# A change to a kernel

A Trainium2 kernel in raw Bass. Each change is traced through the code before it is run; then its result is given, and at the end why.

## The inputs

From the reference program:

~~~python
kernel_name = 'mk_adj_preln_d2_adj_r2_b6dfd7'
~~~

The reference program's inputs, by name, type and shape:

~~~text
x: float32 [32, 256, 128]
adj: float32 [32, 256, 256]
nodemask: float32 [32, 256]
L0_gnn_weight: float32 [5, 128, 128]
L0_gnn_w_ih: float32 [384, 128]
L0_gnn_w_hh: float32 [384, 128]
L0_gnn_b_ih: float32 [384]
L0_gnn_b_hh: float32 [384]
L1_gnn_weight: float32 [128, 128]
L1_gnn_bias: float32 [128]
~~~

## The kernel

This version passes the check below. Parts that the changes do not touch are left out, as marked.

~~~python
import concourse.bass as bass
from concourse import mybir
from contextlib import ExitStack
def build(nc, x, adj, nodemask, w_msg, w_ih, w_hh, b_ih, b_hh, w_conv, b_conv, out):
    F32 = mybir.dt.float32
    F32R = mybir.dt.float32r
    ALU = mybir.AluOpType
    ACT = mybir.ActivationFunctionType
    AX = mybir.AxisListType
    B, N, D = x.shape
    L = w_msg.shape[0]
    P = 128
    K = N // P
    GB = 2
    T = GB * K
    COLS = T * P
    CH = 4
    ROUNDS = B // (GB * CH)
    STEPS = L * CH
    LAST = (L - 1) * CH
    ALL = STEPS * ROUNDS
    EPS = 1e-5
    NQ = 3
    x_v = x.rearrange("b n d -> (b n) d").rearrange("(g t p) d -> g p t d", t=T, p=P)
    out_v = out.rearrange("b n d -> (b n) d").rearrange("(g t p) d -> g p t d", t=T, p=P)
    adj_v = adj.rearrange("b n j -> (b n) j").rearrange("(g t p) j -> g p t j", t=T, p=P)
    ctx = ExitStack()
    with ctx:
        def sb(name, shape, dt=F32):
            return ctx.enter_context(nc.sbuf_tensor(name, shape, dt))
        def per_chain(name, shape, dt=F32, n=CH):
            return [sb(f"{name}{i}", shape, dt) for i in range(n)]
        def bank(name):
            return ctx.enter_context(nc.psum_tensor(name, [P, COLS], F32))
        def sem(name):
            return ctx.enter_context(nc.semaphore(name))
# ... lines 37 to 42 stand in the diff
        small_cols = sb("small_cols", [P, n_mask_rows + 2 * NQ])
        mask_cols = small_cols[:, 0:n_mask_rows]
        b_ih_cols = small_cols[:, n_mask_rows:n_mask_rows + NQ]
        b_hh_cols = small_cols[:, n_mask_rows + NQ:n_mask_rows + 2 * NQ]
        b_rz = sb("b_rz", [P, 2])
        b_out = sb("b_out", [P, T, P])
        u_hi = sb("u_hi", [P, L, NQ * P], F32R)
        u_lo = sb("u_lo", [P, L, NQ * P], F32R)
        v_hi = sb("v_hi", [P, NQ * P], F32R)
        v_lo = sb("v_lo", [P, NQ * P], F32R)
        c_hi = sb("c_hi", [P, P], F32R)
        c_lo = sb("c_lo", [P, P], F32R)
        h = per_chain("h", [P, COLS])
        h_hi = per_chain("h_hi", [P, COLS], F32R)
        h_lo = per_chain("h_lo", [P, COLS], F32R)
        h_end_all = sb("h_end_all", [P, CH * COLS])
        h_end = [h_end_all[:, c * COLS:(c + 1) * COLS] for c in range(CH)]
        n_hi = per_chain("n_hi", [P, T, P], F32R)
        n_lo = per_chain("n_lo", [P, T, P], F32R)
        edge = per_chain("edge", [P, T, N], F32R)
        h0 = per_chain("h0", [P, T, P])
        adj_a = per_chain("adj_a", [P, T, N], n=2)
        adj_b = per_chain("adj_b", [P, T, N])
        x2 = per_chain("x2", [P, T, P])
        h2_all = sb("h2_all", [P, 2 * COLS])
        h2 = [h2_all[:, i * COLS:(i + 1) * COLS].rearrange("p (t d) -> p t d", t=T) for i in range(2)]
        h2_hi = per_chain("h2_hi", [P, T, P], F32R)
        h2_lo = per_chain("h2_lo", [P, T, P], F32R)
        at_hi = per_chain("at_hi", [P, GB, K, N], F32R)
        at_lo = per_chain("at_lo", [P, GB, K, N], F32R)
        g_hi, g_lo = ([a[c][:, 0, :, :].rearrange("p k n -> p (k n)") for c in range(CH)] for a in (at_hi, at_lo))
# ... lines 74 to 79 left out
        p_hi = per_chain("p_hi", [P, COLS], F32R, n=2)
        p_lo = per_chain("p_lo", [P, COLS], F32R, n=2)
        r_g = per_chain("r_g", [P, COLS], n=2)
        z_g = per_chain("z_g", [P, COLS], n=2)
        cand = per_chain("cand", [P, COLS], n=2)
        zh = per_chain("zh", [P, COLS], n=2)
        st1 = per_chain("st1", [P, T, 6])
        st2 = per_chain("st2", [P, T, 6])
        mv1 = per_chain("mv1", [P, 2, T])
        mv2 = per_chain("mv2", [P, 3, T])
# ... lines 90 to 95 stand in the diff
        in_a1 = [sem(f"in_a1_{c}") for c in range(CH)]
        in_x2 = [sem(f"in_x2_{c}") for c in range(CH)]
        in_a2 = [sem(f"in_a2_{c}") for c in range(CH)]
        stored = [sem(f"stored_{c}") for c in range(CH)]
        in_w, in_msg, in_small, in_bias = sem("in_w"), sem("in_msg"), sem("in_small"), sem("in_bias")
        t_ready, p_ready, r_ready, z_ready, gates_ready = (
            sem(n) for n in ("t_ready", "p_ready", "r_ready", "z_ready", "gates_ready"))
        hend_t, adj_t, g_ready, y_ready = (sem(n) for n in ("hend_t", "adj_t", "g_ready", "y_ready"))
        t_hi, p_split_hi, r_done, z_done, n_done = (
# ... lines 105 to 138 stand in the diff
                return 0 <= self.least + d and self.most + d < ROUNDS
            def value(self, per_round, count):
                if isinstance(self.r, int):
                    return self.r * per_round + count
                assert self.least * per_round + count > 0, (per_round, count)
                if per_round not in self.base:
                    self.base[per_round] = self.eng.snap(self.r * per_round)
                key = per_round, count
                if key not in self.counts:
                    self.counts = {key: self.eng.snap(self.base[per_round] + count)}
                return self.counts[key]
            def wait(self, s, per_round, count):
# ... lines 151 to 156 stand in the diff
            with eng.Fori(1, ROUNDS - 1) as r:
                body(Round(eng, r, 1, ROUNDS - 2))
            body(Round(eng, ROUNDS - 1))
            body(Round(eng, ROUNDS))
        block = ctx.enter_context(nc.Block())
        @block.sync
        def _(sp):
# ... lines 164 to 172 left out
            def body(q):
                r = q.r
                if q.group(+1):
                    for c in range(CH):
                        q.wait(h_first, CH, c + 1)
                        sp.dma_start(h0[c][:], x_v[(r + 1) * CH + c]).then_inc(in_x1[c], 16)
                    for c in range(2):
                        q.wait(edge_done, CH, CH + c - 1)
                        sp.dma_start(adj_a[c][:], adj_v[(r + 1) * CH + c]).then_inc(in_a1[c], 16)
                if q.least == -1:
                    sp.dma_start(w_conv_f[:], w_conv).then_inc(in_bias, 16)
                    for t in range(T):
                        sp.dma_start(b_out[:, t, :],
                                     b_conv.rearrange("(o d) -> o d", o=1).broadcast_to((P, P))).then_inc(in_bias, 16)
                if q.group(0):
                    for c in range(CH):
                        q.wait(at_lo_done, GB * CH, -GB * CH + GB * (c + 1))
                        sp.dma_start(adj_b[c][:], adj_v[r * CH + c]).then_inc(in_a2[c], 16)
                if q.group(+1):
                    for c in range(2, CH):
                        q.wait(edge_done, CH, CH + c - 1)
                        sp.dma_start(adj_a[c - 2][:], adj_v[(r + 1) * CH + c]).then_inc(in_a1[c], 16)
                for c in range(CH + 1):
                    if q.group(-1) and c < CH:
                        q.wait(out_done, CH, -CH + c + 1)
                        sp.dma_start(out_v[(r - 1) * CH + c], x2[c][:]).then_inc(stored[c], 16)
                    if q.group(0) and c > 0:
                        q.wait(stored[c - 1], 16, 0)
                        sp.dma_start(x2[c - 1][:], x_v[r * CH + c - 1]).then_inc(in_x2[c - 1], 16)
            rounds(sp, body)
            for c in range(CH):
                sp.wait_ge(stored[c], 16 * ROUNDS)
        @block.tensor
        def _(pe):
# ... lines 207 to 210 left out
            for i in range(NQ):
                last = nc.tensor.transpose(ps_z[:, i * P:(i + 1) * P], w_hh_rows[:, i, :], ident[:])
            last.then_inc(wt_ready, 1)
            pe.wait_ge(in_msg, 16)
            for l in range(L):
                ps = ps_in if l < 4 else ps_p
                last = nc.tensor.transpose(ps[:, l % 4 * P:(l % 4 + 1) * P], w_msg_rows[:, l, :], ident[:])
            last.then_inc(wt_ready, 1)
# ... lines 219 to 228 left out
            def mm3(o, w_hi, w_lo, m_hi, m_lo, start, stop):
                nc.tensor.matmul(o, w_hi, m_hi, start=start, stop=False)
                nc.tensor.matmul(o, w_hi, m_lo, start=False, stop=False)
                return nc.tensor.matmul(o, w_lo, m_hi, start=False, stop=stop)
# ... lines 233 to 235 left out
            def gate_m(o, i, l, k, start):
                w = slice(i * P, (i + 1) * P)
                return mm3(o[:], u_hi[:, l, w], u_lo[:, l, w], p_hi[k % 2][:], p_lo[k % 2][:], start, True)
            def hn_and_r(q, k):
                l, c = k // CH, k % CH
                if l:
                    q.wait(h_hi_done, LAST, k - CH + 1)
                    q.wait(h_lo_done, LAST, k - CH + 1)
# ... lines 244 to 249 left out
                gate_h(ps_r, 0, c, False)
                q.wait(p_split_hi, STEPS, k + 1)
                q.wait(p_split_lo, STEPS, k + 1)
                gate_m(ps_r, 0, l, k, False).then_inc(r_ready, 1)
            def z_and_in(q, k):
                l, c = k // CH, k % CH
                q.wait(z_done, STEPS, k)
                gate_h(ps_z, 1, c, False)
                gate_m(ps_z, 1, l, k, False).then_inc(z_ready, 1)
                q.wait(cand_done, STEPS, k)
                gate_m(ps_in, 2, l, k, True).then_inc(gates_ready, 1)
            def aggregate(q, k):
                c = k % CH
                if k % STEPS < CH:
# ... lines 264 to 266 left out
                    q.wait(edge_done, CH, e)
# ... lines 268 to 270 left out
                q.wait(p_split_hi, STEPS, k)
                q.wait(p_split_lo, STEPS, k)
                for b in range(GB):
                    for i in range(K):
                        t = b * K + i
                        o = ps_p[:, b * N:(b + 1) * N]
                        nc.tensor.matmul(o, n_hi[c][:, t, :], edge[c][:, t, :], start=(i == 0), stop=False)
                        last = nc.tensor.matmul(o, n_lo[c][:, t, :], edge[c][:, t, :],
                                                start=False, stop=(i == K - 1))
                last.then_inc(p_ready, 1)
            def transposes(q, k):
                c = k % CH
                if k % STEPS < CH:
                    q.wait(h0_done, CH, k // STEPS * CH + c + 1)
                else:
                    q.wait(h_done, STEPS, k - CH + 1)
                q.wait(t_hi, STEPS, k)
                q.wait(t_lo, STEPS, k)
                for t in range(T):
# ... lines 290 to 344 stand in the diff
            pe.wait_ge(wt_act, 3)
            pe.wait_ge(wt_dve, 5)
            def body(q):
                for k in range(STEPS):
                    if q.step(k):
# ... lines 350 to 359 stand in the diff
        @block.scalar
        def _(act):
            act.wait_ge(wt_ready, 1)
            nc.scalar.activation(v_hi[:], ps_z[:, 0:NQ * P], ACT.Copy).then_inc(wt_act, 1)
            act.wait_ge(wt_ready, 2)
            nc.scalar.activation(w_msg_t[:, 0:COLS], ps_in[:], ACT.Copy)
            nc.scalar.activation(w_msg_t[:, COLS:L * P], ps_p[:, 0:L * P - COLS], ACT.Copy).then_inc(wt_act, 1)
            for l in range(L):
                act.wait_ge(u_ready, l + 1)
                nc.scalar.activation(u_hi[:, l, :], ps_hn[l % 2][:, 0:NQ * P], ACT.Copy).then_inc(u_hi_done, 1)
            act.wait_ge(in_bias, 16 * (1 + T))
            nc.scalar.activation(c_hi[:], w_conv_f[:], ACT.Copy).then_inc(wt_act, 1)
# ... lines 372 to 394 stand in the diff
                    if q.step(k + 1):
                        q.wait(t_ready, STEPS, k + 2)
                        if (k + 1) % STEPS < CH:
                            q.wait(gates_ready, STEPS, k + 2 - CH)
                            hi(h_hi[c_next][:], ps_t[:]).then_inc(t_hi, 1)
                        else:
                            q.wait(p_ready, STEPS, k + 2 - CH)
                            hi(n_hi[c_next][:].rearrange("p t d -> p (t d)"), ps_t[:]).then_inc(t_hi, 1)
                    if q.step(k - 1):
                        q.wait(cand_done, STEPS, k)
                        nc.scalar.activation(cand[(k - 1) % 2][:], cand[(k - 1) % 2][:], ACT.Tanh,
                                             bias=b_ih_cols[:, 2:3]).then_inc(n_done, 1)
                    if q.step(k):
                        q.wait(r_ready, STEPS, k + 1)
# ... lines 409 to 414 stand in the diff
                        hi(h_hi[(k - 1) % CH][:], h[(k - 1) % CH][:]).then_inc(h_hi_done, 1)
                    if q.step(k + 2) and (k + 2) % STEPS < CH:
                        c = (k + 2) % CH
# ... lines 418 to 442 stand in the diff
            dve.wait_ge(wt_ready, 1)
            nc.vector.tensor_copy(w_ih_t, ps_r[:, 0:NQ * P]).then_inc(wt_dve, 1)
            dve.wait_ge(wt_act, 1)
            nc.vector.tensor_tensor(v_lo[:], ps_z[:, 0:NQ * P], v_hi[:].bitcast(F32),
                                    ALU.subtract).then_inc(wt_dve, 1)
            dve.wait_ge(wt_ready, 3)
            nc.vector.tensor_copy(small_cols[:], ps_t[:, 0:n_mask_rows + 2 * NQ]).then_inc(wt_dve, 1)
            dve.wait_ge(wt_dve, 3)
            nc.vector.tensor_tensor(b_rz[:], b_ih_cols[:, 0:2], b_hh_cols[:, 0:2], ALU.add).then_inc(wt_dve, 1)
            for l in range(L):
                dve.wait_ge(u_hi_done, l + 1)
                nc.vector.tensor_tensor(u_lo[:, l, :], ps_hn[l % 2][:, 0:NQ * P], u_hi[:, l, :].bitcast(F32),
                                        ALU.subtract).then_inc(u_lo_done, 1)
            dve.wait_ge(wt_act, 3)
            nc.vector.tensor_tensor(c_lo[:], w_conv_f[:], c_hi[:].bitcast(F32), ALU.subtract).then_inc(wt_dve, 1)
            def lo(dst, src, part):
                return nc.vector.tensor_tensor(dst, src, part.bitcast(F32), ALU.subtract)
            def statistics(q, src, st, mv, st_done, mv_done, count):
                for t in range(T):
                    last = nc.vector.bn_stats(st[:, t, :], src[:, t, :])
                last.then_inc(st_done, 1)
                q.wait(st_done, CH, count)
                nc.vector.memset(spare[:], 0.0)
# ... lines 466 to 537 stand in the diff
                            lo(h_lo[c_next][:], ps_t[:], h_hi[c_next][:]).then_inc(t_lo, 1)
                        else:
                            lo(n_lo[c_next][:].rearrange("p t d -> p (t d)"), ps_t[:],
                               n_hi[c_next][:].rearrange("p t d -> p (t d)")).then_inc(t_lo, 1)
                    if q.step(k - 1):
                        i = (k - 1) % 2
                        q.wait(n_done, STEPS, k)
                        nc.vector.scalar_tensor_tensor(cand[i][:], z_g[i][:], 1.0, cand[i][:],
                                                       ALU.subtract, ALU.mult).then_inc(zn_done, 1)
                        q.wait(zn_done, STEPS, k)
                        q.wait(zh_done, STEPS, k)
                        dst = h[c_last] if (k - 1) % STEPS < LAST else h_end[c_last]
                        nc.vector.tensor_tensor(dst[:], zh[i][:], cand[i][:], ALU.subtract).then_inc(h_done, 1)
                    if q.step(k):
# ... lines 552 to 591 stand in the diff
                    if q.step(k + 1) and (k + 1) % STEPS < CH:
                        q.wait(t_lo, STEPS, k + 2)
                        nc.gpsimd.tensor_tensor(h[c_next][:], h_hi[c_next][:].bitcast(F32),
                                                h_lo[c_next][:].bitcast(F32), ALU.add).then_inc(h_first, 1)
                    if q.step(k - 1) and (k - 1) % STEPS < LAST:
                        q.wait(h_hi_done, LAST, k)
                        nc.gpsimd.tensor_tensor(h_lo[c_last][:], h[c_last][:], h_hi[c_last][:].bitcast(F32),
                                                ALU.subtract).then_inc(h_lo_done, 1)
                    if q.step(k + 2) and (k + 2) % STEPS < CH:
                        c = (k + 2) % CH
# ... lines 602 to 637 stand in the diff
def kernel(**inputs):
    import numpy as _np
    import concourse.bacc as _bacc
    from concourse import mybir as _mybir
    from concourse.bass_utils import run_bass_kernel_spmd as _run
    nc = _bacc.Bacc("TRN2", target_bir_lowering=False, num_devices=1)
    arrays, args = {}, []
    for name in _INS:
        a = _np.ascontiguousarray(inputs[name])
        arrays[f"in_{name}"] = a
        args.append(nc.dram_tensor(f"in_{name}", a.shape, _mybir.dt.from_np(a.dtype), kind="ExternalInput").ap())
    shape = inputs["x"].shape
    out = nc.dram_tensor("out", shape, _mybir.dt.from_np(_np.dtype("float32")), kind="ExternalOutput").ap()
    build(nc, *args, out)
    return _run(nc, [arrays], core_ids=[0]).results[0]["out"]
~~~

## The check

Each version is built for the chip and then run in the instruction-level simulator with its race detector on. The run must end, and the outputs must be finite and agree with the reference within bounds. A version can fail by a data race, a semaphore race, a deadlock, NaN or inf, wrong values, a read of memory that it has not written, or a refusal by the build. The simulator fills memory that was never written with NaN and refuses most reads of bytes that still belong to an earlier tile.

## Change 1, to the kernel above

~~~diff
--- before.py
+++ after.py
@@ -37,6 +37,7 @@
         ident = sb("ident", [P, P])
         minus_half = sb("minus_half", [P, 2 * T])
         eps = sb("eps", [P, 2 * T])
+        zero = sb("zero", [P, T])
         w_conv_f = sb("w_conv_f", [P, P])
         n_mask_rows = B * K
         small_rows = sb("small_rows", [n_mask_rows + 2 * NQ, P])
@@ -90,6 +91,8 @@
         spare = sb("spare", [P, 1])
         inv1 = per_chain("inv1", [P, T])
         inv2 = per_chain("inv2", [P, 2 * T])
+        shift1 = per_chain("shift1", [P, T])
+        shift2 = per_chain("shift2", [P, T])
         ps_hn = [bank("ps_hn0"), bank("ps_hn1")]
         ps_r, ps_z, ps_in, ps_p, ps_t, ps_x = (bank(n) for n in ("ps_r", "ps_z", "ps_in", "ps_p", "ps_t", "ps_x"))
         in_x1 = [sem(f"in_x1_{c}") for c in range(CH)]
@@ -105,34 +108,81 @@
             sem(n) for n in ("t_hi", "p_split_hi", "r_done", "z_done", "n_done"))
         h_hi_done = sem("h_hi_done")
         n_hi_first = sem("n_hi_first")
+        h0_done, ln2_done, adj_summed = sem("h0_done"), sem("ln2_done"), sem("adj_summed")
         h2_hi_done, at_hi_done, g_hi_done, y_done = (
             sem(n) for n in ("h2_hi_done", "at_hi_done", "g_hi_done", "y_done"))
         t_lo, p_split_lo, rhn_done, cand_done, zn_done, h_done = (
             sem(n) for n in ("t_lo", "p_split_lo", "rhn_done", "cand_done", "zn_done", "h_done"))
-        st1_done, mv1_done, ln1_done, h0_done, edge_done = (
-            sem(n) for n in ("st1_done", "mv1_done", "ln1_done", "h0_done", "edge_done"))
-        adj_summed = sem("adj_summed")
-        x2_done, st2_done, mv2_done, ln2_done, h2_done, at_lo_done, g_lo_done = (
-            sem(n) for n in ("x2_done", "st2_done", "mv2_done", "ln2_done", "h2_done", "at_lo_done", "g_lo_done"))
+        st1_done, mv1_done, edge_done = (
+            sem(n) for n in ("st1_done", "mv1_done", "edge_done"))
+        x2_done, st2_done, mv2_done, h2_done, at_lo_done, g_lo_done = (
+            sem(n) for n in ("x2_done", "st2_done", "mv2_done", "h2_done", "at_lo_done", "g_lo_done"))
         zh_done = sem("zh_done")
         h_lo_done = sem("h_lo_done")
         h_first, n_lo_first, ve1_done, inv1_done, ve2_done, inv2_done, x3_done, h2_lo_done, out_done = (
             sem(n) for n in ("h_first", "n_lo_first", "ve1_done", "inv1_done", "ve2_done", "inv2_done",
                              "x3_done", "h2_lo_done", "out_done"))
+        mi1_done, shift1_done, mi2_done, shift2_done = (
+            sem(n) for n in ("mi1_done", "shift1_done", "mi2_done", "shift2_done"))
         ident0, ident_done, const_done = sem("ident0"), sem("ident_done"), sem("const_done")
         wt_ready, wt_act, wt_dve, u_ready, u_hi_done, u_lo_done = (
             sem(n) for n in ("wt_ready", "wt_act", "wt_dve", "u_ready", "u_hi_done", "u_lo_done"))
-        SECOND = ([("h", c, 0) for c in range(CH)] + [("a", c, b) for c in range(CH) for b in range(GB)]
-                  + [("g", 0, 0), ("g", 1, 0), ("y", 0, 0), ("g", 2, 0), ("y", 1, 0), ("g", 3, 0), ("y", 2, 0),
-                     ("y", 3, 0)])
-        assert len(SECOND) == STEPS
-        SUM_ADJ, NORM2_STATS, NORM2, SPLIT_H2, ADD_BIAS = 0, 4, 7, 8, 11
-        NORM1_STATS, NORM1, EDGES = 11, 14, 16
+        def slots(at, d):
+            out = {}
+            for c, k in enumerate(at):
+                out.setdefault(k, []).append((c, d))
+            return out
+        def joined(*parts):
+            out = {}
+            for part in parts:
+                for k, work in part.items():
+                    out.setdefault(k, []).extend(work)
+            return out
+        CONV = {k: [(p[0], int(p[1]), int(p[2]), -1)] for k, p in enumerate(
+            "h00 a00 h10 a01 h20 a10 h30 a11 a20 a21 a30 a31 g00 g10 y00 g20 y10 g30 y20 y30".split())}
+        def products(text):
+            out = {}
+            for word in text.split():
+                k, p = word.split(":")
+                out.setdefault(int(k), []).append((p[0], int(p[1]), int(p[2]), 0 if p.endswith("'") else -1))
+            return out
+        CONV_LAST_MID = products("1:a00 2:a10 3:a11 4:a21 5:a30 9:g10 11:g20 13:g30 "
+                                 "14:a00' 15:a01' 16:a11' 17:a21' 18:a31'")
+        CONV_LAST = products("0:h00 1:a01 2:h10 3:a20 4:h20 5:a31 6:h30 7:g00 9:y00 11:y10 13:y20 14:y30 "
+                             "15:a10' 16:a20' 17:a30' 18:h00' 19:h10'")
+        CONV_END = products("0:h20 1:h30 2:g00 3:g10 4:y00 5:g20 6:y10 7:g30 8:y20 9:y30")
+        STEADY = dict(
+            conv=CONV, conv_mid={}, banks=[ps_x],
+            sum_adj=slots([0, 1, 2, 4], -1), stats2=slots([2, 4, 6, 8], -1), norm2=slots([3, 5, 7, 9], -1),
+            scale2=slots([5, 7, 9, 11], -1), split2=slots([6, 8, 10, 12], -1), bias=slots([5, 7, 9, 11], -1),
+            stats1=slots([12, 14, 15, 17], 1), norm1=slots([13, 15, 16, 18], 1), edges=slots([16, 17, 18, 19], 1))
+        START = dict(STEADY, stats1={18: [(0, 1), (1, 1)]}, norm1={18: [(0, 1), (1, 1)]}, edges={18: [(0, 1)]})
+        FIRST = dict(STEADY, stats1=joined(STEADY["stats1"], {0: [(2, 0)], 1: [(3, 0)]}),
+                     norm1=joined(STEADY["norm1"], {0: [(2, 0)], 1: [(3, 0)]}),
+                     edges=joined(STEADY["edges"], {0: [(1, 0)], 1: [(2, 0)], 2: [(3, 0)]}))
+        LAST_ROUND = dict(STEADY, conv=CONV_LAST, conv_mid=CONV_LAST_MID,
+                          sum_adj=joined(STEADY["sum_adj"], slots([12, 13, 15, 16], 0)),
+                          stats2=joined(STEADY["stats2"], {19: [(0, 0)]}))
+        END = dict(STEADY, conv=CONV_END, banks=[ps_x, ps_r, ps_z, ps_in], sum_adj={},
+                   stats2={0: [(1, -1)], 1: [(2, -1)], 2: [(3, -1)]}, norm2=slots([0, 1, 2, 3], -1),
+                   scale2=slots([0, 1, 2, 3], -1), split2=slots([1, 2, 3, 4], -1), bias=slots([1, 2, 3, 4], -1))
         class Round:
             def __init__(self, eng, r, first=None, last=None):
                 self.eng, self.r = eng, r
                 self.least, self.most = (r, r) if first is None else (first, last)
                 self.base, self.counts, self.seen = {}, {}, {}
+                self.end = self.least == ROUNDS
+                self.plan = {-1: START, 0: FIRST, ROUNDS - 1: LAST_ROUND, ROUNDS: END}.get(self.least, STEADY)
+                self.products = [p for k in range(STEPS)
+                                 for p in self.work("conv_mid", k) + self.work("conv", k)]
+            def work(self, name, k):
+                return [w for w in self.plan[name].get(k, []) if self.group(w[-1])]
+            def bank(self, product):
+                banks = self.plan["banks"]
+                return banks[self.products.index(product) % len(banks)]
+            def before(self, product):
+                i = self.products.index(product) - len(self.plan["banks"])
+                return self.products[i] if i >= 0 else None
             def step(self, k):
                 return 0 <= self.least * STEPS + k and self.most * STEPS + k < ALL
             def group(self, d):
@@ -151,6 +201,8 @@
                 if self.most * per_round + count > 0 and count > self.seen.get(id(s), (s, count - 1))[1]:
                     self.seen[id(s)] = s, count
                     self.eng.wait_ge(s, self.value(per_round, count))
+        def y_scaled(q, c):
+            return r_g[c % 2][:].rearrange("p (t d) -> p t d", t=T) if q.end else h2[c % 2]
         def rounds(eng, body):
             body(Round(eng, -1))
             body(Round(eng, 0))
@@ -290,55 +342,60 @@
                     src = h0[c][:, t, :] if k % STEPS < CH else h[c][:, t * P:(t + 1) * P]
                     last = nc.tensor.transpose(ps_t[:, t * P:(t + 1) * P], src, ident[:])
                 last.then_inc(t_ready, 1)
-            def bank_x_read(q, k):
-                kind, c, b = SECOND[k]
+            def has_left(q, product):
+                kind, c, b, d = product
                 if kind == "h":
-                    q.wait(x2_done, CH, -CH + c + 1)
+                    q.wait(x2_done, CH, CH * d + c + 1)
                 elif kind == "a":
-                    q.wait(at_hi_done, GB * CH, -GB * CH + GB * c + b + 1)
-                    q.wait(at_lo_done, GB * CH, -GB * CH + GB * c + b + 1)
+                    q.wait(at_hi_done, GB * CH, GB * (CH * d + c) + b + 1)
+                    q.wait(at_lo_done, GB * CH, GB * (CH * d + c) + b + 1)
                 elif kind == "g":
-                    q.wait(g_hi_done, CH, -CH + c + 1)
-                    q.wait(g_lo_done, CH, -CH + c + 1)
+                    q.wait(g_hi_done, CH, CH * d + c + 1)
+                    q.wait(g_lo_done, CH, CH * d + c + 1)
                 else:
-                    q.wait(y_done, CH, -CH + c + 1)
-            def second_conv(q, k):
-                kind, c, b = SECOND[k]
-                if k:
-                    bank_x_read(q, k - 1)
-                elif q.step(1):
+                    q.wait(y_done, CH, CH * d + c + 1)
+            def second_conv(q, product):
+                kind, c, b, d = product
+                if q.before(product):
+                    has_left(q, q.before(product))
+                elif q.end:
+                    q.wait(x2_done, CH, 2 - CH)
+                    q.wait(z_done, STEPS, 0)
+                    q.wait(cand_done, STEPS, 0)
+                else:
                     q.wait(t_hi, STEPS, 2)
-                else:
-                    q.wait(y_done, CH, -CH)
+                ps = q.bank(product)
                 if kind == "h":
-                    q.wait(h_done, STEPS, -CH + c + 1)
+                    q.wait(h_done, STEPS, STEPS * d + LAST + c + 1)
                     for t in range(T):
-                        last = nc.tensor.transpose(ps_x[:, t * P:(t + 1) * P],
+                        last = nc.tensor.transpose(ps[:, t * P:(t + 1) * P],
                                                    h_end[c][:, t * P:(t + 1) * P], ident[:])
                     last.then_inc(hend_t, 1)
                 elif kind == "a":
-                    q.wait(in_a2[c], 16, 0)
+                    q.wait(in_a2[c], 16, 16 * (d + 1))
                     for i in range(K):
                         for n in range(K):
                             last = nc.tensor.transpose(
-                                ps_x[:, i * N + n * P:i * N + (n + 1) * P],
+                                ps[:, i * N + n * P:i * N + (n + 1) * P],
                                 adj_b[c][:, b * K + n, i * P:(i + 1) * P], ident[:])
                     last.then_inc(adj_t, 1)
                 elif kind == "g":
-                    q.wait(h2_hi_done, CH, -CH + c + 1)
-                    q.wait(h2_lo_done, CH, -CH + c + 1)
+                    q.wait(h2_hi_done, CH, CH * d + c + 1)
+                    q.wait(h2_lo_done, CH, CH * d + c + 1)
+                    q.wait(at_hi_done, GB * CH, GB * (CH * d + c + 1))
+                    q.wait(at_lo_done, GB * CH, GB * (CH * d + c + 1))
                     for b in range(GB):
                         for i in range(K):
-                            last = mm3(ps_x[:, b * N:(b + 1) * N],
+                            last = mm3(ps[:, b * N:(b + 1) * N],
                                        h2_hi[c][:, b * K + i, :], h2_lo[c][:, b * K + i, :],
                                        at_hi[c][:, b, i, :], at_lo[c][:, b, i, :], i == 0, i == K - 1)
                     last.then_inc(g_ready, 1)
                 else:
-                    q.wait(g_hi_done, CH, -CH + c + 1)
-                    q.wait(g_lo_done, CH, -CH + c + 1)
+                    q.wait(g_hi_done, CH, CH * d + c + 1)
+                    q.wait(g_lo_done, CH, CH * d + c + 1)
                     for t in range(T):
                         w = slice(t * P, (t + 1) * P)
-                        last = mm3(ps_x[:, w], g_hi[c][:, w], g_lo[c][:, w], c_hi[:], c_lo[:], True, True)
+                        last = mm3(ps[:, w], g_hi[c][:, w], g_lo[c][:, w], c_hi[:], c_lo[:], True, True)
                     last.then_inc(y_ready, 1)
             pe.wait_ge(u_hi_done, L)
             pe.wait_ge(u_lo_done, L)
@@ -350,10 +407,12 @@
                         hn_and_r(q, k)
                     if q.step(k + 1):
                         aggregate(q, k + 1)
+                    for product in q.work("conv_mid", k):
+                        second_conv(q, product)
                     if q.step(k):
                         z_and_in(q, k)
-                    if q.group(-1):
-                        second_conv(q, k)
+                    for product in q.work("conv", k):
+                        second_conv(q, product)
                     if q.step(k + 2):
                         transposes(q, k + 2)
             rounds(pe, body)
@@ -372,23 +431,36 @@
             act.wait_ge(wt_dve, 4)
             def hi(dst, src):
                 return nc.scalar.activation(dst, src, ACT.Copy)
-            def leave_bank_x(q, k):
-                kind, c, b = SECOND[k]
+            def leave(q, product):
+                kind, c, b, d = product
+                ps = q.bank(product)
                 if kind == "a":
-                    q.wait(adj_t, GB * CH, -GB * CH + GB * c + b + 1)
-                    hi(at_hi[c][:, b, :, :].rearrange("p k n -> p (k n)"), ps_x[:]).then_inc(at_hi_done, 1)
+                    q.wait(adj_summed, CH, CH * d + c + 1)
+                    q.wait(adj_t, GB * CH, GB * (CH * d + c) + b + 1)
+                    hi(at_hi[c][:, b, :, :].rearrange("p k n -> p (k n)"), ps[:]).then_inc(at_hi_done, 1)
                 elif kind == "g":
-                    q.wait(g_ready, CH, -CH + c + 1)
-                    hi(g_hi[c], ps_x[:]).then_inc(g_hi_done, 1)
+                    q.wait(g_ready, CH, CH * d + c + 1)
+                    hi(g_hi[c], ps[:]).then_inc(g_hi_done, 1)
                 elif kind == "y":
-                    q.wait(y_ready, CH, -CH + c + 1)
-                    q.wait(h2_lo_done, CH, 0)
+                    q.wait(y_ready, CH, CH * d + c + 1)
+                    q.wait(h2_lo_done, CH, CH * d + min(c + 3, CH))
                     if c >= 2:
-                        q.wait(out_done, CH, -CH + c - 1)
+                        q.wait(out_done, CH, CH * d + c - 1)
                     for t in range(T):
-                        last = nc.scalar.activation(h2[c % 2][:, t, :], ps_x[:, t * P:(t + 1) * P], ACT.Copy,
+                        last = nc.scalar.activation(y_scaled(q, c)[:, t, :], ps[:, t * P:(t + 1) * P], ACT.Copy,
                                                     scale=inv2[c][:, T + t:T + t + 1])
                     last.then_inc(y_done, 1)
+            def sum_adj(q, c, d):
+                q.wait(in_a2[c], 16, 16 * (d + 1))
+                for t in range(T):
+                    last = nc.scalar.activation(at_hi[c][:, t // K, t % K, :], adj_b[c][:, t, :],
+                                                ACT.Copy, accum_out=mv2[c][:, 2, t:t + 1])
+                last.then_inc(adj_summed, 1)
+            def norm(dst, src, inv, shift):
+                for t in range(T):
+                    last = nc.scalar.activation(dst[:, t, :], src[:, t, :], ACT.Relu,
+                                                bias=shift[:, t:t + 1], scale=inv[:, t:t + 1])
+                return last
             def body(q):
                 for k in range(STEPS):
                     c_next = (k + 1) % CH
@@ -409,6 +481,12 @@
                         q.wait(rhn_done, STEPS, k - 1)
                         nc.scalar.activation(r_g[k % 2][:], ps_r[:], ACT.Sigmoid,
                                              bias=b_rz[:, 0:1]).then_inc(r_done, 1)
+                    for product in q.work("conv", k - 1):
+                        leave(q, product)
+                    if q.step(k + 1):
+                        q.wait(p_ready, STEPS, k + 2)
+                        q.wait(gates_ready, STEPS, k)
+                        hi(p_hi[(k + 1) % 2][:], ps_p[:]).then_inc(p_split_hi, 1)
                     if q.step(k - 1) and (k - 1) % STEPS < LAST:
                         q.wait(h_done, STEPS, k)
                         q.wait(gates_ready, STEPS, k)
@@ -418,25 +496,30 @@
                         q.wait(h0_done, CH, (k + 2) // STEPS * CH + c + 1)
                         q.wait(p_ready, STEPS, k + 3 - CH)
                         hi(n_hi[c][:], h0[c][:]).then_inc(n_hi_first, 1)
-                    if q.step(k + 1):
-                        q.wait(p_ready, STEPS, k + 2)
-                        q.wait(gates_ready, STEPS, k)
-                        hi(p_hi[(k + 1) % 2][:], ps_p[:]).then_inc(p_split_hi, 1)
-                    if q.group(-1):
-                        if 0 <= k - SPLIT_H2 < CH:
-                            c = k - SPLIT_H2
-                            q.wait(h2_done, CH, -CH + c + 1)
-                            hi(h2_hi[c][:], h2[c % 2]).then_inc(h2_hi_done, 1)
-                        if k:
-                            leave_bank_x(q, k - 1)
+                    for product in q.work("conv_mid", k):
+                        leave(q, product)
+                    for c, d in q.work("norm1", k):
+                        q.wait(shift1_done, CH, CH * d + c + 1)
+                        norm(h0[c], h0[c], inv1[c], shift1[c]).then_inc(h0_done, 1)
+                    for c, d in q.work("norm2", k):
+                        q.wait(shift2_done, CH, CH * d + c + 1)
+                        q.wait(x2_done, CH, CH * d + c + 1)
+                        if c >= 2:
+                            q.wait(h2_lo_done, CH, CH * d + c - 1)
+                        norm(h2[c % 2], x2[c], inv2[c], shift2[c]).then_inc(ln2_done, 1)
+                    for c, d in q.work("sum_adj", k):
+                        sum_adj(q, c, d)
+                    for c, d in q.work("split2", k):
+                        q.wait(h2_done, CH, CH * d + c + 1)
+                        hi(h2_hi[c][:], h2[c % 2]).then_inc(h2_hi_done, 1)
                     if q.step(k):
                         q.wait(z_ready, STEPS, k + 1)
                         q.wait(zn_done, STEPS, k - 1)
                         q.wait(zh_done, STEPS, k - 1)
                         nc.scalar.activation(z_g[k % 2][:], ps_z[:], ACT.Sigmoid,
                                              bias=b_rz[:, 1:2]).then_inc(z_done, 1)
-                if q.group(-1):
-                    leave_bank_x(q, STEPS - 1)
+                for product in q.work("conv", STEPS - 1):
+                    leave(q, product)
             rounds(act, body)
         @block.vector
         def _(dve):
@@ -466,72 +549,47 @@
                 for t in range(T):
                     last = nc.vector.bn_aggr(mv[:, 0:2, t], st[:, t, :])
                 last.then_inc(mv_done, 1)
-            def leave_bank_x(q, k):
-                kind, c, b = SECOND[k]
+            def leave(q, product):
+                kind, c, b, d = product
+                ps = q.bank(product)
                 if kind == "h":
-                    q.wait(hend_t, CH, -CH + c + 1)
-                    q.wait(in_x2[c], 16, 0)
+                    q.wait(hend_t, CH, CH * d + c + 1)
+                    q.wait(in_x2[c], 16, 16 * (d + 1))
                     for t in range(T):
-                        col = ((q.r - 1) * CH + c) * T + t
+                        col = ((q.r + d) * CH + c) * T + t
                         last = nc.vector.scalar_tensor_tensor(
-                            x2[c][:, t, :], ps_x[:, t * P:(t + 1) * P], mask_cols[:, bass.ds(col, 1)],
+                            x2[c][:, t, :], ps[:, t * P:(t + 1) * P], mask_cols[:, bass.ds(col, 1)],
                             x2[c][:, t, :], ALU.mult, ALU.add)
                     last.then_inc(x2_done, 1)
                 elif kind == "a":
-                    q.wait(at_hi_done, GB * CH, -GB * CH + GB * c + b + 1)
-                    lo(at_lo[c][:, b, :, :].rearrange("p k n -> p (k n)"), ps_x[:],
+                    q.wait(at_hi_done, GB * CH, GB * (CH * d + c) + b + 1)
+                    lo(at_lo[c][:, b, :, :].rearrange("p k n -> p (k n)"), ps[:],
                        at_hi[c][:, b, :, :].rearrange("p k n -> p (k n)")).then_inc(at_lo_done, 1)
                 elif kind == "g":
-                    q.wait(g_hi_done, CH, -CH + c + 1)
-                    lo(g_lo[c], ps_x[:], g_hi[c]).then_inc(g_lo_done, 1)
-            def before_work(q, k):
-                if k:
-                    leave_bank_x(q, k - 1)
-                if 0 <= k - SUM_ADJ < CH:
-                    c = k - SUM_ADJ
-                    q.wait(in_a2[c], 16, 0)
-                    nc.vector.reduce_sum(mv2[c][:, 2, :], adj_b[c][:], AX.X).then_inc(adj_summed, 1)
-                if 0 <= k - NORM2_STATS < CH:
-                    c = k - NORM2_STATS
-                    q.wait(x2_done, CH, -CH + c + 1)
-                    statistics(q, x2[c], st2[c], mv2[c], st2_done, mv2_done, -CH + c + 1)
-                if 0 <= k - NORM2 < CH:
-                    c = k - NORM2
-                    q.wait(inv2_done, CH, -CH + c + 1)
-                    if c >= 2:
-                        q.wait(h2_lo_done, CH, -CH + c - 1)
-                    for t in range(T):
-                        last = nc.vector.tensor_scalar(h2[c % 2][:, t, :], x2[c][:, t, :], mv2[c][:, 0, t:t + 1],
-                                                       inv2[c][:, t:t + 1], ALU.subtract, ALU.mult)
-                    last.then_inc(ln2_done, 1)
-                    q.wait(ln2_done, CH, -CH + c + 1)
-                    for t in range(T):
-                        last = nc.vector.tensor_scalar(h2[c % 2][:, t, :], h2[c % 2][:, t, :], 0.0,
-                                                       inv2[c][:, T + t:T + t + 1], ALU.max, ALU.mult)
-                    last.then_inc(h2_done, 1)
-            def after_work(q, k):
-                if 0 <= k - NORM1_STATS < CH:
-                    c = k - NORM1_STATS
-                    q.wait(in_x1[c], 16, 32)
-                    statistics(q, h0[c], st1[c], mv1[c], st1_done, mv1_done, CH + c + 1)
-                if 0 <= k - NORM1 < CH:
-                    c = k - NORM1
-                    q.wait(inv1_done, CH, CH + c + 1)
-                    for t in range(T):
-                        last = nc.vector.tensor_scalar(h0[c][:, t, :], h0[c][:, t, :], mv1[c][:, 0, t:t + 1],
-                                                       inv1[c][:, t:t + 1], ALU.subtract, ALU.mult)
-                    last.then_inc(ln1_done, 1)
-                    q.wait(ln1_done, CH, CH + c + 1)
-                    nc.vector.tensor_scalar(h0[c][:], h0[c][:], 0.0, None, ALU.max).then_inc(h0_done, 1)
-                if 0 <= k - EDGES < CH:
-                    c = k - EDGES
-                    q.wait(in_a1[c], 16, 32)
-                    q.wait(p_ready, STEPS, LAST + c + 1)
+                    q.wait(g_hi_done, CH, CH * d + c + 1)
+                    lo(g_lo[c], ps[:], g_hi[c]).then_inc(g_lo_done, 1)
+            def extras(q, k):
+                for c, d in q.work("edges", k):
+                    q.wait(in_a1[c], 16, 16 * (d + 1))
+                    q.wait(p_ready, STEPS, STEPS * (d - 1) + LAST + c + 1)
                     nc.vector.tensor_scalar(edge[c][:], adj_a[c % 2][:], 0.0, None,
                                             ALU.not_equal).then_inc(edge_done, 1)
+                for c, d in q.work("stats1", k):
+                    q.wait(in_x1[c], 16, 16 * (d + 1))
+                    statistics(q, h0[c], st1[c], mv1[c], st1_done, mv1_done, CH * d + c + 1)
+                for c, d in q.work("stats2", k):
+                    q.wait(x2_done, CH, CH * d + c + 1)
+                    statistics(q, x2[c], st2[c], mv2[c], st2_done, mv2_done, CH * d + c + 1)
+                for c, d in q.work("scale2", k):
+                    q.wait(ln2_done, CH, CH * d + c + 1)
+                    nc.vector.tensor_tensor(h2[c % 2], h2[c % 2],
+                                            inv2[c][:, T:2 * T].unsqueeze(2).broadcast_to((P, T, P)),
+                                            ALU.mult).then_inc(h2_done, 1)
             def body(q):
                 for k in range(STEPS):
                     c_next, c_last = (k + 1) % CH, (k - 1) % CH
+                    if q.least < 0:
+                        extras(q, k)
                     if q.step(k + 1):
                         q.wait(t_hi, STEPS, k + 2)
                         if (k + 1) % STEPS < CH:
@@ -552,40 +610,48 @@
                         q.wait(r_done, STEPS, k + 1)
                         nc.vector.scalar_tensor_tensor(cand[k % 2][:], ps_hn[k % 2][:], b_hh_cols[:, 2:3],
                                                        r_g[k % 2][:], ALU.add, ALU.mult).then_inc(rhn_done, 1)
+                    for product in q.work("conv", k - 1):
+                        leave(q, product)
                     if q.step(k + 1):
                         q.wait(p_split_hi, STEPS, k + 2)
                         lo(p_lo[(k + 1) % 2][:], ps_p[:], p_hi[(k + 1) % 2][:]).then_inc(p_split_lo, 1)
-                    if q.group(-1):
-                        before_work(q, k)
-                    if q.group(+1):
-                        after_work(q, k)
+                    for product in q.work("conv_mid", k):
+                        leave(q, product)
+                    if q.least >= 0:
+                        extras(q, k)
                     if q.step(k):
                         q.wait(gates_ready, STEPS, k + 1)
                         q.wait(rhn_done, STEPS, k + 1)
                         nc.vector.tensor_tensor(cand[k % 2][:], ps_in[:], cand[k % 2][:],
                                                 ALU.add).then_inc(cand_done, 1)
-                if q.group(-1):
-                    leave_bank_x(q, STEPS - 1)
+                for product in q.work("conv", STEPS - 1):
+                    leave(q, product)
             rounds(dve, body)
         @block.gpsimd
         def _(pool):
             nc.gpsimd.memset(ident[:], 0.0).then_inc(ident0, 1)
             nc.gpsimd.memset(minus_half[:], -0.5).then_inc(const_done, 1)
             nc.gpsimd.memset(eps[:], EPS).then_inc(const_done, 1)
+            nc.gpsimd.memset(zero[:], 0.0).then_inc(const_done, 1)
             pool.wait_ge(ident0, 1)
             nc.gpsimd.affine_select(out=ident[:], in_=ident[:], compare_op=ALU.not_equal, fill=1.0, base=0,
                                     pattern=[[-1, P]], channel_multiplier=1).then_inc(ident_done, 1)
-            pool.wait_ge(const_done, 2)
-            def inverse_roots(q, dst, src, added, done, count):
-                nc.gpsimd.tensor_tensor(dst, src, eps[:, 0:dst.shape[1]], ALU.add).then_inc(added, 1)
+            pool.wait_ge(const_done, 3)
+            def roots(q, mv, inv, shift, n, added, rooted, timed, done, count):
+                nc.gpsimd.tensor_tensor(inv[:], mv[:, 1:n, :].rearrange("p s t -> p (s t)"),
+                                        eps[:, 0:(n - 1) * T], ALU.add).then_inc(added, 1)
                 q.wait(added, CH, count)
-                nc.gpsimd.tensor_tensor(dst, dst, minus_half[:, 0:dst.shape[1]], ALU.pow).then_inc(done, 1)
-            def store_ready(q, k):
-                kind, c, b = SECOND[k]
+                nc.gpsimd.tensor_tensor(inv[:], inv[:], minus_half[:, 0:(n - 1) * T], ALU.pow).then_inc(rooted, 1)
+                q.wait(rooted, CH, count)
+                nc.gpsimd.tensor_tensor(shift[:], mv[:, 0, :], inv[:, 0:T], ALU.mult).then_inc(timed, 1)
+                q.wait(timed, CH, count)
+                nc.gpsimd.tensor_tensor(shift[:], zero[:], shift[:], ALU.subtract).then_inc(done, 1)
+            def store_ready(q, product):
+                kind, c, b, d = product
                 if kind == "y":
-                    q.wait(y_done, CH, -CH + c + 1)
-                    q.wait(x3_done, CH, -CH + c + 1)
-                    nc.gpsimd.tensor_tensor(x2[c][:], x2[c][:], h2[c % 2], ALU.add).then_inc(out_done, 1)
+                    q.wait(y_done, CH, CH * d + c + 1)
+                    q.wait(x3_done, CH, CH * d + c + 1)
+                    nc.gpsimd.tensor_tensor(x2[c][:], x2[c][:], y_scaled(q, c), ALU.add).then_inc(out_done, 1)
             def body(q):
                 for k in range(STEPS):
                     c_next, c_last = (k + 1) % CH, (k - 1) % CH
@@ -602,36 +668,30 @@
                         q.wait(n_hi_first, CH, (k + 2) // STEPS * CH + c + 1)
                         nc.gpsimd.tensor_tensor(n_lo[c][:], h0[c][:], n_hi[c][:].bitcast(F32),
                                                 ALU.subtract).then_inc(n_lo_first, 1)
-                    if q.group(-1):
-                        if 0 <= k - NORM2_STATS < CH:
-                            c = k - NORM2_STATS
-                            q.wait(adj_summed, CH, -CH + c + 1)
-                            q.wait(mv2_done, CH, -CH + c + 1)
-                            inverse_roots(q, inv2[c][:], mv2[c][:, 1:3, :].rearrange("p s t -> p (s t)"),
-                                          ve2_done, inv2_done, -CH + c + 1)
-                        if 0 <= k - SPLIT_H2 < CH:
-                            c = k - SPLIT_H2
-                            q.wait(h2_hi_done, CH, -CH + c + 1)
-                            nc.gpsimd.tensor_tensor(h2_lo[c][:], h2[c % 2], h2_hi[c][:].bitcast(F32),
-                                                    ALU.subtract).then_inc(h2_lo_done, 1)
-                        if 0 <= k - ADD_BIAS < CH:
-                            c = k - ADD_BIAS
-                            q.wait(ln2_done, CH, -CH + c + 1)
-                            nc.gpsimd.tensor_tensor(x2[c][:], x2[c][:], b_out[:], ALU.add).then_inc(x3_done, 1)
-                        if k:
-                            store_ready(q, k - 1)
-                    if q.group(+1) and 0 <= k - NORM1_STATS < CH:
-                        c = k - NORM1_STATS
-                        q.wait(mv1_done, CH, CH + c + 1)
-                        inverse_roots(q, inv1[c][:], mv1[c][:, 1, :], ve1_done, inv1_done, CH + c + 1)
+                    for c, d in q.work("stats1", k):
+                        q.wait(mv1_done, CH, CH * d + c + 1)
+                        roots(q, mv1[c], inv1[c], shift1[c], 2, ve1_done, inv1_done, mi1_done, shift1_done, CH * d + c + 1)
+                    for c, d in q.work("stats2", k):
+                        q.wait(adj_summed, CH, CH * d + c + 1)
+                        q.wait(mv2_done, CH, CH * d + c + 1)
+                        roots(q, mv2[c], inv2[c], shift2[c], 3, ve2_done, inv2_done, mi2_done, shift2_done, CH * d + c + 1)
+                    for c, d in q.work("bias", k):
+                        q.wait(ln2_done, CH, CH * d + c + 1)
+                        nc.gpsimd.tensor_tensor(x2[c][:], x2[c][:], b_out[:], ALU.add).then_inc(x3_done, 1)
+                    for c, d in q.work("split2", k):
+                        q.wait(h2_hi_done, CH, CH * d + c + 1)
+                        nc.gpsimd.tensor_tensor(h2_lo[c][:], h2[c % 2], h2_hi[c][:].bitcast(F32),
+                                                ALU.subtract).then_inc(h2_lo_done, 1)
+                    for product in q.work("conv", k - 1):
+                        store_ready(q, product)
                     if q.step(k):
                         q.wait(z_done, STEPS, k + 1)
                         if k < CH:
                             q.wait(h_first, CH, k + 1)
                         nc.gpsimd.tensor_tensor(zh[k % 2][:], z_g[k % 2][:], h[k % CH][:],
                                                 ALU.mult).then_inc(zh_done, 1)
-                if q.group(-1):
-                    store_ready(q, STEPS - 1)
+                for product in q.work("conv", STEPS - 1):
+                    store_ready(q, product)
             rounds(pool, body)
 _INS = ["x", "adj", "nodemask", "L0_gnn_weight", "L0_gnn_w_ih", "L0_gnn_w_hh", "L0_gnn_b_ih", "L0_gnn_b_hh",
         "L1_gnn_weight", "L1_gnn_bias"]
~~~

### Trace

1. Hunks in order.
- Tiles: adds `zero` [P,T], `shift1` and `shift2` per chain.
- Semaphores and plan: drops `ln1_done`; adds `mi1/shift1/mi2/shift2_done`. `SECOND` and its offsets give way to `slots`, `products` and the plans START, FIRST, STEADY, LAST_ROUND, END; `Round` gains `work`, `bank`, `before`.
- `y_scaled`: the y result goes to `r_g` in the END round, otherwise to `h2`.
- PE: `second_conv` takes a product with its own `d`, a bank from the plan and new waits; `conv_mid` comes before `z_and_in`.
- ACT: `leave`, `sum_adj` (writes `at_hi`, accumulates into `mv2`), `norm` (in-place Relu on `h0`, or `x2` to `h2`); `p_hi` moves earlier.
- DVE: normalisation removed; `extras` holds edges, statistics and `scale2`, first in the body when `q.least < 0`.
- Pool: `roots` also computes the negative shift; work is taken from the plan.

2. Sizes. `COLS` is 512 by the bank, so T=4, K=2, N=256. CONV has twenty words, and the removed assert tied its predecessor's length to STEPS, so STEPS=20, L=5, LAST=16, CH=4. New tiles hold 16 bytes each per partition, nine in all, 144 bytes of data; the full total cannot be formed from the printed lines, and the growth is small.

3. Are names and register values legal at build time? `ln1_done` has no remaining user. `h0_done`, `ln2_done` and `adj_summed` are still declared, once each. In the loop round `least` is 1, so `q.wait(out_done, CH, CH * d + c - 1)` with d=-1, c=2 gives 4-4+1=1, which meets the assert in `value`. `work` filters by `self.group(w[-1])`, so round 0 drops d=-1 and the END round keeps it. No refusal is visible here.

4. New operands. `tensor_tensor(h2, h2, inv2 broadcast, mult)` is VectorE on SBUF. `norm` is an ACTIVATE with [P,1] bias and scale pointers, which the Trainium skill's ScalarE page describes as func(scale*in+bias). With shift = 0 - mean*inv that is relu((x-mean)*inv), the old result. Pool's `roots` touches SBUF only, and `zero` is covered by `pool.wait_ge(const_done, 3)`, the third memset included. These operands close.

5. The first round, r=-1. `step(k)` needs -20+k >= 0, so it is false for all k up to 19; `step(k + 1)` is first true at k=19, `step(k + 2)` at k=18. START has `stats1={18: [(0, 1), (1, 1)]}`, the same for `norm1`, and `edges={18: [(0, 1)]}`. Nothing of `norm1` stands before 18.

6. DVE at k=18, with `extras` first. Edge c=0 waits `in_a1[0]` for -16+32=16, and `p_ready` for -20+0+17=-3, which is not emitted. `stats1` for c=0,1 waits `in_x1` for 16, then gives `st1_done` and `mv1_done` 1 and 2. Pool at k=18: its `step(k + 2)` block stands ahead of `stats1`: c=0, wait `n_hi_first` (2+18)//20*4+0+1=5, less 4, so 1. Only after it comes `q.wait(mv1_done, ...)` and `roots`. So on Pool the roots for c=0 stand behind `n_hi_first >= 1`. What gives that increment?

7. ACT at k=18. `n_hi_first` is incremented by `hi(n_hi[c][:], h0[c][:]).then_inc(n_hi_first, 1)`, preceded by `q.wait(h0_done, CH, (k + 2) // STEPS * CH + c + 1)`. Value: -1*4 + (1*4+0+1) = 1. The condition `self.most * per_round + count > 0` is 1 > 0, and nothing was seen before, so `wait_ge(h0_done, 1)` is emitted. The companion `p_ready` wait is -20+17=-3, skipped.

8. Who increments `h0_done`? Formerly DVE did, by `nc.vector.tensor_scalar(h0..., ALU.max).then_inc(h0_done, 1)` in `after_work`; that line is removed. The only one now is ACT's `norm(h0[c], h0[c], inv1[c], shift1[c]).then_inc(h0_done, 1)` under `for c, d in q.work("norm1", k)`. In the ACT body the order is: r sigmoid, `conv` leaves, `p_hi`, `h_hi`, the `step(k + 2)` block, `conv_mid`, then `norm1`. So at k=18 the wait on `h0_done >= 1` comes before the instruction that would make it 1, on the same queue.

9. Could something on ACT run past it? The skill's PSUM page states ScalarE's queue is strict FIFO, so the later Relu cannot overtake the held copy. Could an earlier `norm1` exist? START is `dict(STEADY, ..., norm1={18: ...})`, which replaces the steady slots 13, 15, 16, 18. Is there an early branch for `q.least < 0` on ACT, as DVE has? The printed body begins with `c_next` and then `if q.step(k + 1):`; the hunk and the kernel's context cover this stretch, and no such branch appears. The suspicion leads to the failure.

10. The loop closes twice. ACT waits for its own later `norm`; and Pool holds `roots`, which feeds `shift1_done`, behind `n_hi_first`, which ACT cannot give. PE's `transposes(q, 20)` also waits `h0_done` for 1 and stops. DVE stops at k=19 on `t_hi >= 1`.

11. The same shape recurs in FIRST: `norm1` gets `{0: [(2, 0)]}`, while ACT at k=0 first waits `h0_done` for 0+0+2+1=3 in the `step(2)` block. Against START's two increments that is one short. STEADY is sound here: c=0 is normalised at 13 and read at 18; c=3 at 18, and read at k=1 of the next round.

12. Remaining places, briefly. `sum_adj` uses `at_hi[c]` as scratch; its old reader, g's matmul, ended before ACT's earlier `g_ready` wait, and the "a" leave follows by `adj_summed`. PE's g waits for `at_hi_done` and `at_lo_done` of both halves. END's first products are guarded by `z_done`, `cand_done` and `x2_done`. None of these is reached.

13. Could a race be reported before the stall? Before k=18 of round -1, ACT and Pool issue only set-up work, of which only the extra `zero` memset is new. DVE's statistics wait for `in_x1` and end in `mv1_done`. No unordered pair shows in the printed lines; part of PE's set-up is left out.

14. Forecast: ACT stops in the first round at `wait_ge(h0_done, 1)`, with the sole increment behind it on that queue, on every schedule. Expected outcome is a deadlock, ahead of anything in the later rounds.

Verdict before the run: it deadlocks (chance of passing: 3 in 100).

### Result

The version deadlocked.

~~~text
DeadlockException: Deadlock detected!
simulate(): machine quiescent with 49 timeline(s) still parked — deadlock:
  core 0 I-343: parked on SemWait { wait: SyncWait { sync_type: semaphore, id: 140, ant_name: Some("h0_done"), wait_mode: sem_ge_imm, wait_value: Some(1), wait_reg: None }, receive_overhead_ns: 29 }
  core 0 I-3539: parked on SemWait { wait: SyncWait { sync_type: semaphore, id: 140, ant_name: Some("h0_done"), wait_mode: sem_ge_imm, wait_value: Some(1), wait_reg: None }, receive_overhead_ns: 8 }
[cut]
~~~

## Trying a fix

Steps 8, 10 and 11 found it: both printed waits are `h0_done` at 1, with `norm1` behind `n_hi` on ACT. A repair needs producers first. DVE's FIRST `edges` likewise follow `p_split_hi`; LAST_ROUND's `y` leaves at 10 and 12 await same-step `split2`.

~~~diff
--- before.py
+++ after.py
@@ -163,5 +163,6 @@
         LAST_ROUND = dict(STEADY, conv=CONV_LAST, conv_mid=CONV_LAST_MID,
                           sum_adj=joined(STEADY["sum_adj"], slots([12, 13, 15, 16], 0)),
-                          stats2=joined(STEADY["stats2"], {19: [(0, 0)]}))
+                          stats2=joined(STEADY["stats2"], {19: [(0, 0)]}),
+                          split2=slots([6, 8, 9, 11], -1))
         END = dict(STEADY, conv=CONV_END, banks=[ps_x, ps_r, ps_z, ps_in], sum_adj={},
                    stats2={0: [(1, -1)], 1: [(2, -1)], 2: [(3, -1)]}, norm2=slots([0, 1, 2, 3], -1),
@@ -492,4 +493,7 @@
                         q.wait(gates_ready, STEPS, k)
                         hi(h_hi[(k - 1) % CH][:], h[(k - 1) % CH][:]).then_inc(h_hi_done, 1)
+                    for c, d in q.work("norm1", k):
+                        q.wait(shift1_done, CH, CH * d + c + 1)
+                        norm(h0[c], h0[c], inv1[c], shift1[c]).then_inc(h0_done, 1)
                     if q.step(k + 2) and (k + 2) % STEPS < CH:
                         c = (k + 2) % CH
@@ -499,7 +503,4 @@
                     for product in q.work("conv_mid", k):
                         leave(q, product)
-                    for c, d in q.work("norm1", k):
-                        q.wait(shift1_done, CH, CH * d + c + 1)
-                        norm(h0[c], h0[c], inv1[c], shift1[c]).then_inc(h0_done, 1)
                     for c, d in q.work("norm2", k):
                         q.wait(shift2_done, CH, CH * d + c + 1)
@@ -589,5 +590,5 @@
                 for k in range(STEPS):
                     c_next, c_last = (k + 1) % CH, (k - 1) % CH
-                    if q.least < 0:
+                    if q.least < 1:
                         extras(q, k)
                     if q.step(k + 1):
@@ -618,5 +619,5 @@
                     for product in q.work("conv_mid", k):
                         leave(q, product)
-                    if q.least >= 0:
+                    if q.least >= 1:
                         extras(q, k)
                     if q.step(k):
@@ -664,4 +665,7 @@
                         nc.gpsimd.tensor_tensor(h_lo[c_last][:], h[c_last][:], h_hi[c_last][:].bitcast(F32),
                                                 ALU.subtract).then_inc(h_lo_done, 1)
+                    for c, d in q.work("stats1", k):
+                        q.wait(mv1_done, CH, CH * d + c + 1)
+                        roots(q, mv1[c], inv1[c], shift1[c], 2, ve1_done, inv1_done, mi1_done, shift1_done, CH * d + c + 1)
                     if q.step(k + 2) and (k + 2) % STEPS < CH:
                         c = (k + 2) % CH
@@ -669,7 +673,4 @@
                         nc.gpsimd.tensor_tensor(n_lo[c][:], h0[c][:], n_hi[c][:].bitcast(F32),
                                                 ALU.subtract).then_inc(n_lo_first, 1)
-                    for c, d in q.work("stats1", k):
-                        q.wait(mv1_done, CH, CH * d + c + 1)
-                        roots(q, mv1[c], inv1[c], shift1[c], 2, ve1_done, inv1_done, mi1_done, shift1_done, CH * d + c + 1)
                     for c, d in q.work("stats2", k):
                         q.wait(adj_summed, CH, CH * d + c + 1)
~~~

ACT now issues `norm1` before the `h0_done` wait, and Pool issues `roots` before `n_hi_first`. DVE issues FIRST's early edges before waiting for `p_split_hi`. LAST_ROUND splits chains 2 and 3 at steps 9 and 11, ahead of the `y` leaves at 10 and 12. No count or space total changes. The main risk is a race in the new conv plans or in left-out lines, which the first deadlock hid. Chance of passing: 77 in 100.

The patched version passed the check.

The stall is gone and the check passes, though the patched version was not run on a chip. The patch cures the fault and keeps START's and FIRST's deferred work. In exchange, all of round 0's `extras` now stand ahead of DVE's recurrence work, more than the early edges need. That hunk rests on the left-out value `e`. Neither it nor the `split2` hunk was run alone, so no run proves either needed. By the printed code the `split2` hunk is needed, as shown below.

## Why change 1 failed

On a FIFO queue a wait must not precede an increment without which it cannot be met, nor an instruction on which that increment depends. The rule comes from the code plus the Trainium skill's PSUM page. Before the change DVE gave that increment, from a normalisation that began at k=14, so ACT's early wait was harmless.

By the code, LAST_ROUND broke the same rule through a second engine: ACT waited for Pool's `h2_lo_done`, which needs `h2_hi_done` from later on ACT. A chip's in-order ACT queue would hang too.

The trace in hindsight. The forecast was right. Steps 7 to 9 decided it: the wait for 1, its sole increment, and their order on ACT.

Step 12 is false in "its old reader, g's matmul": `g_hi` is `at_hi[c][:, 0]`, so y's matmul reads those bytes last. ACT's earlier `y_ready` wait closes that. Step 12 also passed over the LAST_ROUND stall: y00, placed at 9, leaves at k=10 and waits `h2_lo_done` for chains 0 to 2, while ACT's `split2` for c=2 came later in k=10. This is by the code; no run reached it unpatched.

Step 11's second fault, in FIRST, is real by the code, and the patched version lacks it. That step did not follow DVE's edge for chain 1 behind its `p_split_hi` wait, which likely depends on that edge. Step 13 leaned partly on left-out set-up.

To carry over. When a change moves a wait or an increment on a strict FIFO queue, check that everything the wait depends on, also through other queues, can be issued before it. Do so in the special first and last rounds as well as the steady one, and compare the order inside a loop step where both fall in the same step.
